# Front of the attention pipeline: shared-weight loads in pieces, extra matmuls on a zero tile in the first trips, and the place of the spectrum products on the vector engine

A Trainium2 kernel in raw Bass, reviewed for correctness before it was run.

## The reference

~~~python
import numpy as np
import jax
import jax.numpy as jnp
def _softmax(x, axis=-1):
    return jax.nn.softmax(x, axis=axis)
def _gelu(x):
    return jax.nn.gelu(x, approximate=True)
def _silu(x):
    return jax.nn.silu(x)
def _sigmoid(x):
    return jax.nn.sigmoid(x)
def _layernorm(x, axis=-1, eps=1e-05):
    m = jnp.mean(x, axis=axis, keepdims=True)
    v = jnp.var(x, axis=axis, keepdims=True)
    return (x - m) / jnp.sqrt(v + eps)
def _scatter_add(tgt, idx, src, axis=0):
    return tgt.at[idx].add(src)
def _segment_sum(src, seg, n):
    return jax.ops.segment_sum(src, seg, n)
kernel_name = 'mk_xattn_ffn_d1_seqx_r8_fab4b9'
def setup_inputs(seed: int=0):
    np.random.seed(seed)
    _w = jnp.asarray
    def _rec_inputs():
        import jax
        import jax.numpy as jnp
        _rk = jax.random.key(seed)
        x = -0.000125 + 0.9999 * jax.random.normal(jax.random.fold_in(_rk, 1), (32, 64, 512), jnp.float32)
        _lenS = 64 - jax.random.randint(jax.random.fold_in(_rk, 7), (32,), 0, max(1, 64 // 4) + 1, jnp.int32)
        _lenS2 = 64 - jax.random.randint(jax.random.fold_in(_rk, 8), (32,), 0, max(1, 64 // 4) + 1, jnp.int32)
        _ctx_4096P = jax.random.normal(jax.random.fold_in(_rk, 11), (32, 16, 512), jnp.float32)
        _ctx_4096c = jax.random.dirichlet(jax.random.fold_in(_rk, 511), 0.3 * jnp.ones((16,), jnp.float32), (32, 64))
        _ctx_4096t = jnp.einsum('bsk,bkd->bsd', _ctx_4096c, _ctx_4096P)
        _ctx_4096t = _ctx_4096t * jax.lax.rsqrt(jnp.mean(jnp.square(_ctx_4096t)) + 1e-12) * 0.953939
        ctx_4096 = -1.52775e-05 + 0.999936 * (_ctx_4096t + 0.3 * jax.random.normal(jax.random.fold_in(_rk, 611), (32, 64, 512), jnp.float32))
        return (x, ctx_4096)
    x, ctx_4096 = _rec_inputs()
    def _L0_xattn_setup():
        import jax, jax.numpy as jnp
        import numpy as np
        H = 8
        C = 2
        def _autocorrelation(Q, K, V):
            B, L, D = Q.shape
            d = D // H
            q = Q.reshape(B, L, H, d).transpose(0, 2, 1, 3)
            k = K.reshape(B, L, H, d).transpose(0, 2, 1, 3)
            v = V.reshape(B, L, H, d).transpose(0, 2, 1, 3)
            qf = jnp.fft.fft(q, axis=2)
            kf = jnp.fft.fft(k, axis=2)
            corr = jnp.fft.ifft(qf * jnp.conj(kf), axis=2).real
            topk = int(C * np.log(L))
            w, idx = jax.lax.top_k(corr.transpose(0, 1, 3, 2), topk)
            w = jax.nn.softmax(w, axis=-1)
            pos = jnp.arange(L)[:, None]
            out = jnp.zeros_like(v)
            for i in range(topk):
                g = jnp.minimum(idx[:, :, None, :, i] + pos, L - 1)
                out = out + w[:, :, None, :, i] * jnp.take_along_axis(v, g, axis=2)
            return out.transpose(0, 2, 1, 3).reshape(B, L, D)
        key = jax.random.key(seed)
        k1, k2, k3 = jax.random.split(key, 3)
        B, L, D = (16, 64, 512)
        Q = jax.random.normal(k1, (B, L, D), dtype=jnp.float32)
        K = jax.random.normal(k2, (B, L, D), dtype=jnp.float32)
        V = jax.random.normal(k3, (B, L, D), dtype=jnp.float32)
        return {'Q': Q, 'K': K, 'V': V}
    _L0_xattn_all = _L0_xattn_setup()
    _L0_xattn_in = {k: v for k, v in _L0_xattn_all.items() if k in ()}
    del _L0_xattn_all
    def _L0_ffn_setup():
        import jax, jax.numpy as jnp
        import numpy as np
        HIDDEN = 512
        MOE_INTER = 128
        SHARED_INTER = 512
        NUM_EXPERTS = 16
        TOP_K = 2
        def _moe_forward(x, gate_w, w_gate_up, w_down, shared_w_gate_up, shared_w_down):
            orig_shape = x.shape
            x2 = x.reshape(-1, orig_shape[-1])
            gu_s = x2 @ shared_w_gate_up.T
            g_s, u_s = jnp.split(gu_s, 2, axis=-1)
            shared_out = jax.nn.silu(g_s) * u_s @ shared_w_down.T
            logits = x2 @ gate_w.T
            probs = jax.nn.softmax(logits, axis=-1)
            topk_vals, topk_idx = jax.lax.top_k(probs, TOP_K)
            topk_vals = topk_vals / jnp.sum(topk_vals, axis=-1, keepdims=True)
            combine = jnp.sum(jax.nn.one_hot(topk_idx, NUM_EXPERTS, dtype=x2.dtype) * topk_vals[..., None], axis=1)
            gu = jnp.einsum('th,eih->eti', x2, w_gate_up)
            g, u = jnp.split(gu, 2, axis=-1)
            act = jax.nn.silu(g) * u
            out_e = jnp.einsum('eti,ehi->eth', act, w_down)
            moe_out = jnp.einsum('eth,te->th', out_e, combine)
            return (moe_out + shared_out).reshape(orig_shape)
        key = jax.random.key(seed)
        ks = jax.random.split(key, 6)
        s = 0.02
        hidden_states = jax.random.normal(ks[0], (2, 256, HIDDEN), dtype=jnp.float32)
        gate_w = jax.random.normal(ks[1], (NUM_EXPERTS, HIDDEN), dtype=jnp.float32) * s
        w_gate_up = jax.random.normal(ks[2], (NUM_EXPERTS, 2 * MOE_INTER, HIDDEN), dtype=jnp.float32) * s
        w_down = jax.random.normal(ks[3], (NUM_EXPERTS, HIDDEN, MOE_INTER), dtype=jnp.float32) * s
        shared_w_gate_up = jax.random.normal(ks[4], (2 * SHARED_INTER, HIDDEN), dtype=jnp.float32) * s
        shared_w_down = jax.random.normal(ks[5], (HIDDEN, SHARED_INTER), dtype=jnp.float32) * s
        return {'hidden_states': hidden_states, 'gate_w': gate_w, 'w_gate_up': w_gate_up, 'w_down': w_down, 'shared_w_gate_up': shared_w_gate_up, 'shared_w_down': shared_w_down}
    _L0_ffn_all = _L0_ffn_setup()
    _L0_ffn_in = {k: v for k, v in _L0_ffn_all.items() if k in ('gate_w', 'w_gate_up', 'w_down', 'shared_w_gate_up', 'shared_w_down')}
    del _L0_ffn_all
    return {'x': x, 'ctx_4096': ctx_4096, 'L0_ffn_gate_w': _L0_ffn_in['gate_w'], 'L0_ffn_w_gate_up': _L0_ffn_in['w_gate_up'], 'L0_ffn_w_down': _L0_ffn_in['w_down'], 'L0_ffn_shared_w_gate_up': _L0_ffn_in['shared_w_gate_up'], 'L0_ffn_shared_w_down': _L0_ffn_in['shared_w_down']}
def reference(x, ctx_4096, L0_ffn_gate_w, L0_ffn_w_gate_up, L0_ffn_w_down, L0_ffn_shared_w_gate_up, L0_ffn_shared_w_down):
    import jax
    import jax.numpy as jnp
    def _L0_xattn_ref(Q, K, V):
        import jax, jax.numpy as jnp
        import numpy as np
        H = 8
        C = 2
        def _autocorrelation(Q, K, V):
            B, L, D = Q.shape
            d = D // H
            q = Q.reshape(B, L, H, d).transpose(0, 2, 1, 3)
            k = K.reshape(B, L, H, d).transpose(0, 2, 1, 3)
            v = V.reshape(B, L, H, d).transpose(0, 2, 1, 3)
            qf = jnp.fft.fft(q, axis=2)
            kf = jnp.fft.fft(k, axis=2)
            corr = jnp.fft.ifft(qf * jnp.conj(kf), axis=2).real
            topk = int(C * np.log(L))
            w, idx = jax.lax.top_k(corr.transpose(0, 1, 3, 2), topk)
            w = jax.nn.softmax(w, axis=-1)
            pos = jnp.arange(L)[:, None]
            out = jnp.zeros_like(v)
            for i in range(topk):
                g = jnp.minimum(idx[:, :, None, :, i] + pos, L - 1)
                out = out + w[:, :, None, :, i] * jnp.take_along_axis(v, g, axis=2)
            return out.transpose(0, 2, 1, 3).reshape(B, L, D)
        return _autocorrelation(Q, K, V)
    def _L0_ffn_ref(hidden_states, gate_w, w_gate_up, w_down, shared_w_gate_up, shared_w_down):
        import jax, jax.numpy as jnp
        import numpy as np
        HIDDEN = 512
        MOE_INTER = 128
        SHARED_INTER = 512
        NUM_EXPERTS = 16
        TOP_K = 2
        def _moe_forward(x, gate_w, w_gate_up, w_down, shared_w_gate_up, shared_w_down):
            orig_shape = x.shape
            x2 = x.reshape(-1, orig_shape[-1])
            gu_s = x2 @ shared_w_gate_up.T
            g_s, u_s = jnp.split(gu_s, 2, axis=-1)
            shared_out = jax.nn.silu(g_s) * u_s @ shared_w_down.T
            logits = x2 @ gate_w.T
            probs = jax.nn.softmax(logits, axis=-1)
            topk_vals, topk_idx = jax.lax.top_k(probs, TOP_K)
            topk_vals = topk_vals / jnp.sum(topk_vals, axis=-1, keepdims=True)
            combine = jnp.sum(jax.nn.one_hot(topk_idx, NUM_EXPERTS, dtype=x2.dtype) * topk_vals[..., None], axis=1)
            gu = jnp.einsum('th,eih->eti', x2, w_gate_up)
            g, u = jnp.split(gu, 2, axis=-1)
            act = jax.nn.silu(g) * u
            out_e = jnp.einsum('eti,ehi->eth', act, w_down)
            moe_out = jnp.einsum('eth,te->th', out_e, combine)
            return (moe_out + shared_out).reshape(orig_shape)
        return _moe_forward(hidden_states, gate_w, w_gate_up, w_down, shared_w_gate_up, shared_w_down)
    x = x + _L0_xattn_ref(_layernorm(x, axis=-1), ctx_4096, ctx_4096)
    x = x + _L0_ffn_ref(_layernorm(x, axis=-1), L0_ffn_gate_w, L0_ffn_w_gate_up, L0_ffn_w_down, L0_ffn_shared_w_gate_up, L0_ffn_shared_w_down)
    return x
_drawn_inputs = setup_inputs
def setup_inputs(seed=0):
    import zlib
    import numpy as np
    out = dict(_drawn_inputs(seed))
    spreads = {}
    factors = {'L0_ffn_gate_w': 4.719,
     'L0_ffn_w_gate_up': 4.378,
     'L0_ffn_w_down': 4.408,
     'L0_ffn_shared_w_gate_up': 2.816,
     'L0_ffn_shared_w_down': 2.808}
    for name, (base, spread) in spreads.items():
        noise = np.random.default_rng([zlib.crc32(name.encode()), seed]).standard_normal(out[name].shape)
        drawn = base * np.exp(spread * noise) if base else spread * noise
        out[name] = jnp.asarray(drawn.astype(out[name].dtype))
    for name, factor in factors.items():
        out[name] = (out[name] * factor).astype(out[name].dtype)
    return out
~~~

## The kernel before

This version passed the check below.

Parts that the change does not touch are left out, as marked.

~~~python
from contextlib import ExitStack
import numpy as np
import concourse.bass as bass
from concourse import mybir
F32 = mybir.dt.float32
F32R = mybir.dt.float32r
I32 = mybir.dt.int32
U32 = mybir.dt.uint32
ALU = mybir.AluOpType
ACT = mybir.ActivationFunctionType
AX = mybir.AxisListType
P = 128
SEQS, L, D = 32, 64, 512
TOKENS = SEQS * L
PAIRS = TOKENS // P
KB = D // P
TOPK = 8
SEGS = 2 * KB
E = 16
INTER = 128
SHARED = 512
SB = SHARED // P
CHOICES = 2
SLOT_TILES = (CHOICES * TOKENS + E * (P - 1)) // P
JW = SLOT_TILES + 1
RING = 4
EXPERT = KB * 2 * INTER + D
DOWN = KB * 2 * INTER
SLOT = 2 * EXPERT
ROWS_LOW, ROWS_HIGH = 4, 8
ROWS = ROWS_LOW + ROWS_HIGH
XG = 6
GROUPS = 4
GT = PAIRS // GROUPS
EPS = 1e-5
EVEN = 96
HALF = 64
TAKEN = -3.0e38
YTILES = 10
YBUFS = YTILES * CHOICES
SPLIT_FIRST = 2
# ... lines 42 to 77 left out
CONSTANTS = [
# ... lines 79 to 84 left out
EARLY = 3 + 4 * P
def constants():
    p = np.arange(P)
    values = {
# ... lines 89 to 92 left out
        "count": np.tile(p, (P, 1)), "tile_edge": np.tile(np.where(np.arange(E) > 0, P * np.arange(E), -1), (P, 1)),
# ... lines 94 to 97 left out
def build(nc, x, ctx, consts, gate, w_experts, sh_gu, sh_down, out):
    with ExitStack() as stack:
        def sb(name, shape, dt=F32):
            return stack.enter_context(nc.sbuf_tensor(name, shape, dt))
        def over(tenants):
            held = ExitStack()
            made = [held.enter_context(nc.sbuf_tensor(n, [P, w], dt)) for n, w, dt in tenants]
# ... lines 105 to 107 left out
        def sem(name):
            sems[name] = stack.enter_context(nc.semaphore(name))
# ... lines 110 to 115 left out
        x2_rows = nc.dram_tensor("x2_rows", [TOKENS, D], F32, kind="Internal").ap()
        x_slots = nc.dram_tensor("x_slots", [SLOT_TILES * P, D], F32, kind="Internal").ap()
        y_rows = nc.dram_tensor("y_rows", [SLOT_TILES * P, D], F32, kind="Internal").ap()
# ... lines 119 to 132 left out
        RAW = KB * 2 * SHARED + SB * D
# ... lines 134 to 148 left out
        xn = silu_sb[:, :]
        ctx_first = [[cut() for _ in range(2)] for _ in range(3)]
        ctx_rest = [cut() for _ in range(3)]
        products_in = [cut(), cut()]
        expz, lagw, lagwT = cut(), cut(), cut()
        out_prod = [cut(), cut()]
# ... lines 155 to 160 left out
        assert SB * P == D and GT == SB
        def tile_of(tensor, p):
            return tensor[:, bass.ds(p * D, D)]
        def act_block(m):
            return sh_act.rearrange("p (t m n) -> p t m n", t=GT, m=SB)[:, :, m]
        raw = [where[:, 0:EXPERT] for where in (x2T, spare)]
        xg = [where[:, EXPERT:EXPERT + D] for where in (x2T, spare)] + [tile_of(x2T, t) for t in range(GT, 2 * GT)]
        assert EXPERT + D <= GT * D and len(xg) == XG
        y_out = [xg_sb[:, i * D:(i + 1) * D] for i in range(2)]
# ... lines 170 to 175 left out
        def row_place(t):
            return t if t < ROWS_LOW else ROWS_LOW + (t - ROWS_LOW) % ROWS_HIGH
        def row_turn(t):
            return 1 if t < ROWS else 2
        def row_buffer(t):
            i = row_place(t)
            return rows_low[:, i * D:(i + 1) * D] if i < ROWS_LOW else shgu_sb[:, (i - ROWS_LOW) * D:(i - ROWS_LOW + 1) * D]
        def slot(e):
            return ring[:, e % RING * SLOT:(e % RING + 1) * SLOT]
        y_in = [x2T[:, i * D:(i + 1) * D] for i in range(2 * GT)]
        y_in += [ring_f32[:, i * D:(i + 1) * D] for i in range(YBUFS - 2 * GT)]
        assert (YBUFS - 2 * GT) * D <= 2 * SLOT
# ... lines 188 to 220 left out
        bank = [stack.enter_context(nc.psum_tensor(f"bank{i}", [P, D], F32)) for i in range(8)]
        ps_rest, ps_in0, ps_in1, ps_corr, ps_T, ps_w0, ps_w1, ps_out = bank
        ps_in, ps_w = (ps_in0, ps_in1), (ps_w0, ps_w1)
        ps_xgT, ps_gu, ps_y, ps_actT = bank[1:3], bank[6:8], bank[3:5], bank[5]
        ps_gate, ps_up, ps_shared = (bank[1], bank[6]), bank[2], (bank[0], bank[5], bank[3], bank[4])
        ps_rank, ps_total = bank[3], bank[4]
        early_loaded, const_loaded = sem("early_loaded"), sem("const_loaded")
        x_loaded, ctx_loaded = [sem("x_loaded0"), sem("x_loaded1")], [sem("ctx_loaded0"), sem("ctx_loaded1")]
        gate_loaded, shgu_loaded, shd_loaded = sem("gate_loaded"), sem("shgu_loaded"), sem("shd_loaded")
        x2_stored = [sem("x2_stored0"), sem("x2_stored1")]
        stats_done = [sem("x_stats_done"), sem("resid_stats_done")]
# ... lines 232 to 236 left out
        ctx_hi_ready, ctx_lo_ready = sem("ctx_hi_ready"), sem("ctx_lo_ready")
        xn_ready, x_spectrum = sem("xn_ready"), sem("x_spectrum")
        ctx_first_psum, ctx_first_ready = sem("ctx_first_psum"), sem("ctx_first_ready")
        ctx_rest_psum, ctx_rest_ready = sem("ctx_rest_psum"), sem("ctx_rest_ready")
        products_ready, corr_psum = sem("products_ready"), sem("corr_psum")
        maxima_ready, top_neg_ready, top_diff_ready = sem("maxima_ready"), sem("top_neg_ready"), sem("top_diff_ready")
        lags_marked, top_exp_ready = sem("lags_marked"), sem("top_exp_ready")
# ... lines 244 to 253 left out
        tables_ready, pos_ready = sem("tables_ready"), sem("pos_ready")
        zeros_ready, slots_zeroed = sem("zeros_ready"), sem("slots_zeroed")
        rows_loaded = [sem(f"rows_loaded{i}") for i in range(ROWS)]
        rows_scattered = [sem(f"rows_scattered{i}") for i in range(ROWS)]
# ... lines 258 to 287 left out
        WEIGHT_BLOCKS = [(i % 2, i // 2) for i in range(2 * SB)]
# ... lines 289 to 301 left out
        def _(sp):
            def load_pair(h, b):
                p = 2 * h + b
                wait(sp, ctx_rest_psum, p - 1)
                wait(sp, stats_done[0], p - 1)
                sp.dma_start(tile_of(resid, p), x[bass.ds(p * P, P), :]).then_inc(x_loaded[b], 16)
                sp.dma_start(ctx_in[b], ctx[bass.ds(p * P, P), :]).then_inc(ctx_loaded[b], 16)
            def iteration(h, b, n):
                if live(n, 2) and n != -2:
                    load_pair(h + 1, b)
                if live(n, -2):
                    p, pb = pair(h, b, -2)
                    sp.wait_ge(x2n_ready, p + 1)
                    sp.dma_start(x2_rows[bass.ds(p * P, P), :], x2n[pb]).then_inc(x2_stored[pb], 16)
                if live(n, 0):
                    for j in range(n * SLOT_TILES // PAIRS, (n + 1) * SLOT_TILES // PAIRS):
                        sp.wait_ge(zeros_ready, 1)
                        sp.dma_start(x_slots[j * P:(j + 1) * P, :], tile_of(x2T, PAIRS - 1)).then_inc(slots_zeroed, 16)
                if n == 2:
                    sp.dma_start(shgu_sb[:, :], sh_gu[:, :]).then_inc(shgu_loaded, 16)
                    sp.dma_start(shd_sb[:, :], sh_down[:, :]).then_inc(shd_loaded, 16)
            sp.dma_start(tile_of(resid, 0), x[0:P, :]).then_inc(x_loaded[0], 16)
            sp.dma_start(const_sb[:, 0:EARLY], consts[:, 0:EARLY]).then_inc(early_loaded, 16)
            sp.dma_start(ctx_in[0], ctx[0:P, :]).then_inc(ctx_loaded[0], 16)
            sp.dma_start(const_sb[:, EARLY:], consts[:, EARLY:]).then_inc(const_loaded, 16)
            sp.dma_start(gate_sb[:, :], gate[:, :]).then_inc(gate_loaded, 16)
            run(iteration)
            for b in range(2):
                sp.wait_ge(x2_stored[b], 16 * PAIRS // 2)
            for t in range(PAIRS):
                if t == ROWS_LOW:
                    sp.wait_ge(sh_up_psum, SB)
                    sp.wait_ge(weights_lo_ready, 2 * SB)
                if t >= ROWS:
                    sp.wait_ge(rows_scattered[row_place(t)], 16 * CHOICES)
                sp.dma_start(row_buffer(t), x2_rows[t * P:(t + 1) * P, :]).then_inc(rows_loaded[row_place(t)], 16)
# ... lines 338 to 350 left out
            with sp.Fori(0, PAIRS) as t:
                sp.wait_ge(y_added, t + 1)
                sp.wait_ge(sh_added, t + 1)
                sp.dma_start(out[bass.ds(t * P, P), :], tile_of(resid, t)).then_inc(out_stored, 16)
            sp.wait_ge(out_stored, 16 * PAIRS)
        @block.tensor
        def _(pe):
            mm = nc.tensor.matmul
            def split_product(ps, a, b, start, stop):
                terms = ((0, 0), (0, 1), (1, 0))
                for n, (i, k) in enumerate(terms):
                    last = mm(ps, a[i], b[k], start=start and n == 0, stop=stop and n == len(terms) - 1)
                return last
            def of_halves(halves, pick):
                return tuple(pick(half) for half in halves)
            def each_sequence(psums, w, data, width):
                for s in range(2):
                    rows = slice(s * HALF, (s + 1) * HALF)
                    last = mm(psums[s][0:width, :], w[rows, 0:width], data[rows, :], start=True, stop=True)
                return last
            def iteration(h, b, n):
                if n == 0:
                    pe.wait_ge(const_loaded, 16)
                    pe.wait_ge(gate_loaded, 16)
                if live(n, 0):
                    pe.wait_ge(products_ready, n + 1)
                    wait(pe, masked, n)
                    for c in range(KB):
                        for s in range(2):
                            at = c * P + s * L
                            last = mm(ps_corr[:, at:at + L], products_in[s][0:EVEN, c * P:(c + 1) * P], C["corr"][0:EVEN, :],
                                      start=True, stop=True)
                    last.then_inc(corr_psum, 1)
                if n == PAIRS:
                    shared_half(0, 0, 0, range(2, KB))
                if live(n, -1):
                    pe.wait_ge(lagw_ready, n)
                    wait(pe, x2T_ready, n - 2)
                    for c in range(KB):
                        cols = slice(c * P, (c + 1) * P)
                        last = nc.tensor.transpose(ps_T[:, cols], lagw[:, cols], C["identity"])
                    last.then_inc(lagwT_psum, 1)
                if n == PAIRS + 1:
                    shared_half(0, 0, 1, range(2, KB))
                    shared_half(0, 1, 0, range(2))
                if n == PAIRS + 2:
                    shared_half(0, 1, 0, range(2, 3))
                if live(n, 1):
                    pe.wait_ge(ctx_lo_ready, n + 2)
                    terms = ((0, 0), (0, 1), (1, 0))
                    for k, (i, j) in enumerate(terms):
                        for s in range(2):
                            rows = slice(s * HALF, (s + 1) * HALF)
                            last = mm(ps_in[s][:, :], matrices_halves[i][rows, 0:P], ctx_halves[j][rows, :],
                                      start=k == 0, stop=k == len(terms) - 1)
                    last.then_inc(ctx_first_psum, 1)
                if n == PAIRS - 1:
                    pe.wait_ge(shgu_loaded, 16)
                    pe.wait_ge(x2T_kept, GT)
                    shared_half(0, 0, 0, range(2))
                if live(n, -1):
                    pe.wait_ge(lagwT_ready, n)
                    wait(pe, out_products_ready, n - 1)
                    each_sequence(ps_w, C["first"], lagwT, P).then_inc(w_first_psum, 1)
                    wait(pe, ctx_rest_ready, min(n + 1, PAIRS))
                    mm(ps_rest[:, :], C["rest"], lagwT, start=True, stop=True).then_inc(w_rest_psum, 1)
                if live(n, -3):
                    pb = (n - 3) % 2
                    pe.wait_ge(x2T_ready, n - 2)
                    wait(pe, resid_ready, min(n - 1, PAIRS))
                    for c in range(KB):
                        last = mm(ps_out[:, 0:E], x2T_tile[pb][:, c * P:(c + 1) * P], gate_sb[:, c * E:(c + 1) * E],
                                  start=c == 0, stop=c == KB - 1)
                    last.then_inc(logits_psum, 1)
                if live(n, 1):
                    pe.wait_ge(xn_ready, n + 2)
                    pe.wait_ge(ctx_first_ready, n + 2)
                    each_sequence(ps_in, C["first"], xn, EVEN).then_inc(x_spectrum, 1)
                    wait(pe, w_rest_ready, n)
                    split_product(ps_rest[:, :], of_halves(matrices_halves, lambda w: w[:, P:2 * P]), ctx_halves,
                                  True, True).then_inc(ctx_rest_psum, 1)
                if n == PAIRS:
                    shared_half(0, 0, 1, range(2))
                if live(n, -1):
# ... lines 435 to 437 left out
                    for s in range(2):
                        mm(ps_out[s * HALF:(s + 1) * HALF, :], C["out_first"], out_prod[s], start=True, stop=False, skip_group_check=True)
                    pe.wait_ge(out_rest_ready, n)
                    mm(ps_out[:, :], C["out_rest"], w_rest, start=False, stop=True, skip_group_check=True).then_inc(out_psum, 1)
                if live(n, -2):
                    pe.wait_ge(x2n_ready, n - 1)
                    wait(pe, lagwT_ready, min(n, PAIRS))
                    for c in range(KB):
                        cols = slice(c * P, (c + 1) * P)
                        last = nc.tensor.transpose(ps_T[:, cols], x2n[n % 2][:, cols], C["identity"])
                    last.then_inc(x2T_psum, 1)
            def shared_tokens(g, c, where=x2T):
                cols = where[:, bass.ds(g * GT * D, GT * D)]
                return cols.rearrange("p (t c n) -> p c t n", t=GT, c=KB)[:, c]
            def shared_half(g, m, part, blocks=range(KB)):
                ps, done, read = ((ps_gate[m % 2], sh_gate_psum, sh_silu), (ps_up, sh_up_psum, sh_act_ready))[part]
                if 0 in blocks:
                    wait(pe, read, g * SB + m + part - 1)
                for c in blocks:
                    col = c * 2 * SHARED + part * SHARED + m * P
                    last = mm(ps[:, :].rearrange("p (t n) -> p t n", t=GT), shgu_sb[:, col:col + P], shared_tokens(g, c),
                              start=c == 0, stop=c == KB - 1)
                if KB - 1 in blocks:
                    last.then_inc(done, 1)
            def shared_down(g, t):
                if t == 0:
                    pe.wait_ge(sh_act_ready, (g + 1) * SB)
                for m in range(SB):
                    last = mm(ps_shared[t][:, :], sh_act[:, (t * SB + m) * P:(t * SB + m + 1) * P],
                              shd_sb[:, m * D:(m + 1) * D], start=m == 0, stop=m == SB - 1)
                last.then_inc(sh_out_psum, 1)
            def split_half(g, m, part):
# ... lines 470 to 497 left out
            def split_down_late(g, t):
                for m in range(SB):
                    split_down_part(g, t, m)
            pe.wait_ge(matrices_lo_ready, 1)
            run(iteration)
            shared_half(0, 1, 0, range(3, KB))
            pe.wait_ge(logits_ready, PAIRS)
            shared_half(0, 1, 1)
            pe.wait_ge(chosen_ready, 1)
            mm(ps_rank[:, 0:PAIRS * E], C["earlier"], chosen_any, start=True, stop=True)
            mm(ps_total[:, 0:PAIRS * E], C["ones"], chosen_any, start=True, stop=True).then_inc(counts_psum, 1)
            shared_half(0, 2, 0)
            shared_half(0, 2, 1)
            shared_half(0, 3, 0)
            shared_half(0, 3, 1)
            pe.wait_ge(shd_loaded, 16)
            shared_down(0, 0)
            shared_down(0, 1)
            pe.wait_ge(pos_ready, 1)
            shared_down(0, 2)
            shared_down(0, 3)
            for i, (part, m) in enumerate(WEIGHT_BLOCKS):
                pe.wait_ge(weights_lo_ready, i + 1)
                split_half(1, m, part)
            def transposes(j):
                pe.wait_ge(xg_loaded[j % XG], 16 * (j // XG + 1))
                wait(pe, xgT_lo_ready, j - 1)
                for c in range(KB):
                    cols = slice(c * P, (c + 1) * P)
                    last = nc.tensor.transpose(ps_xgT[j % 2][:, cols], xg[j % XG][:, cols], C["identity"])
                last.then_inc(xgT_psum, 1)
            def weights_at(j):
# ... lines 530 to 543 left out
            def down(j, at):
                pe.wait_ge(actT_lo_ready, j + 1)
                wait(pe, y_ready, j - 1)
                split_product(ps_y[j % 2][:, :], actT_halves[j % 2], of_expert(at, DOWN, D), True, True).then_inc(expert_tiles, 1)
            pe.wait_ge(down_lo_ready, SB)
            split_down_early(1)
# ... lines 550 to 586 left out
        def _(act):
# ... lines 588 to 596 left out
            def weights_hi(first, last):
                for part, m in WEIGHT_BLOCKS[first:last]:
                    copy(weight_block(shgu_hi, part, m), weight_block(shgu_sb, part, m)).then_inc(weights_hi_ready, 1)
            def iteration(h, b, n):
                if live(n, -3):
# ... lines 602 to 605 left out
                if n == PAIRS + 2:
                    act.wait_ge(x2T_ready, PAIRS)
                    act.wait_ge(slots_zeroed, 16 * SLOT_TILES)
                    copy(tile_of(x2T, PAIRS - 1), x2T_tile[(PAIRS - 1) % 2]).then_inc(x2T_kept, 1)
                if live(n, -1):
                    act.wait_ge(lagwT_psum, n)
                    wait(act, w_rest_psum, n - 1)
                    copy(lagwT, ps_T[:, :]).then_inc(lagwT_ready, 1)
                if live(n, 1):
                    act.wait_ge(ctx_first_psum, n + 2)
                    wait(act, out_products_ready, n - 1)
                    copy(ctx_first[(n + 1) % 3][0], ps_in[0][:, :])
                    copy(ctx_first[(n + 1) % 3][1], ps_in[1][:, :]).then_inc(ctx_first_ready, 1)
                if n == PAIRS + 1:
                    shared_silu(0, 0)
# ... lines 621 to 632 left out
                if live(n, -3):
                    act.wait_ge(logits_psum, n - 2)
                    copy(logits[:, (n - 3) * E:(n - 2) * E], ps_out[:, 0:E]).then_inc(logits_ready, 1)
                if live(n, -2):
                    wait(act, x2T_psum, n - 3)
                    wait(act, x2_stored[n % 2], 16 * ((n - 2) // 2))
                    normalise(1, x2n[n % 2], tile_of(resid, n - 2), n - 2, x2n_ready)
                if live(n, 1):
                    act.wait_ge(ctx_rest_psum, n + 2)
                    wait(act, out_rest_ready, n - 1)
                    copy(ctx_rest[(n + 1) % 3], ps_rest[:, :]).then_inc(ctx_rest_ready, 1)
                if live(n, 2):
                    p = n + 2
                    act.wait_ge(ctx_loaded[p % 2], 16 * (p // 2 + 1))
                    wait(act, ctx_rest_psum, p)
                    copy(ctx_halves[0], ctx_in[p % 2]).then_inc(ctx_hi_ready, 1)
                    wait(act, x_spectrum, p)
                    normalise(0, xn, tile_of(resid, p), p, xn_ready)
                if n == PAIRS - 1:
                    act.wait_ge(shgu_loaded, 16)
                    weights_hi(0, 2)
                if n == PAIRS:
                    weights_hi(2, 5)
                if n == PAIRS + 1:
                    weights_hi(5, 8)
            act.wait_ge(early_loaded, 16)
            copy(matrices_halves[0], C["context"]).then_inc(matrices_hi_ready, 1)
            run(iteration)
            def down_weights_hi(m):
                copy(shd_hi[:, m * D:(m + 1) * D], shd_sb[:, m * D:(m + 1) * D]).then_inc(down_hi_ready, 1)
            def split_tokens_hi(g, tiles=range(GT)):
                for t in tiles:
                    wait(act, sh_up_psum, g * SB if g > 1 else 0)
                    copy(tokens_hi[:, t * D:(t + 1) * D], tile_of(x2T, g * GT + t)).then_inc(tokens_hi_ready, 1)
            def split_act_hi(g, m):
                wait(act, sh_out_psum, g * GT)
# ... lines 669 to 677 left out
                nc.scalar.activation(silu_e[j % 2], ps_gu[j % 2][:, 0:INTER], ACT.Silu).then_inc(silu_ready, 1)
            def expert_act_hi(j):
                act.wait_ge(actT_psum, j + 1)
                if j >= 2:
                    act.wait_ge(expert_tiles, j)
                copy(actT_halves[j % 2][0], ps_actT[:, 0:P]).then_inc(actT_hi_ready, 1)
            def copy_y(j):
                act.wait_ge(expert_tiles, j + 2)
                wait(act, y_stored[j % 2], 16 * (j // 2))
                copy(y_out[j % 2], ps_y[j % 2][:, :]).then_inc(y_ready, 1)
            def first_experts_hi(e):
                act.wait_ge(raw_loaded[e], 16)
                copy(slot(e)[:, 0:EXPERT], raw[e]).then_inc(first_hi, 1)
            shared_silu(0, 1)
            split_tokens_hi(1)
            act.wait_ge(shd_loaded, 16)
            for m in range(SB):
                down_weights_hi(m)
            shared_silu(0, 2)
            shared_silu(0, 3)
            act.wait_ge(route_diff, 1)
            nc.scalar.activation(r_exp[:, :], r_exp[:, :], ACT.Exp).then_inc(route_exp, 1)
            for m in range(SB):
                shared_silu(1, m)
                split_act_hi(1, m)
            all_scattered(act)
            act.wait_ge(sh_out_psum, GT)
            act.wait_ge(down_lo_ready, SB)
            for e in range(SPLIT_FIRST):
                first_experts_hi(e)
            slots_hi(0)
# ... lines 709 to 729 left out
            for m in range(SB):
                shared_silu(3, m)
                split_act_hi(3, m)
        @block.vector
        def _(dve):
            tt, ts, stt = nc.vector.tensor_tensor, nc.vector.tensor_scalar, nc.vector.scalar_tensor_tensor
            def shared_multiply(g, m):
                dve.wait_ge(sh_silu, g * SB + m + 1)
                dve.wait_ge(sh_up_psum, g * SB + m + 1)
                tt(act_block(m), by_tile(ps_up[:, :]), by_tile(silu_sb[:, :]), ALU.mult).then_inc(sh_act_ready, 1)
            def moments(which, src, p):
                nc.vector.bn_stats(stats[which][:, :], src).then_inc(stats_done[which], 1)
                dve.wait_ge(stats_done[which], p + 1)
                apart(dve, dve_passed)
                nc.vector.bn_aggr(meanvar[which][:, :], stats[which][:, :]).then_inc(meanvar_ready[which], 1)
            def iteration(h, b, n):
                if live(n, -2):
                    p = n - 2
                    dve.wait_ge(out_psum, p + 1)
                    tt(tile_of(resid, p), ps_out[:, :], tile_of(resid, p), ALU.add).then_inc(resid_ready, 1)
                    dve.wait_ge(resid_ready, p + 1)
                    apart(dve, dve_passed)
                    moments(1, tile_of(resid, p), p)
                if n == PAIRS + 1:
                    shared_multiply(0, 0)
                lags, tops = segs(ps_corr[:, :]), segs(top_v[:, :])
                if live(n, 0):
                    dve.wait_ge(corr_psum, n + 1)
                    apart(dve, dve_passed)
                    for s in range(SEGS):
                        last = nc.vector.max(tops[:, s], lags[:, s])
                    last.then_inc(maxima_ready, 1)
                if live(n, 2):
                    p = n + 2
                    wait(dve, xn_ready, p)
                    dve.wait_ge(x_loaded[p % 2], 16 * (p // 2 + 1))
                    apart(dve, dve_passed)
                    moments(0, tile_of(resid, p), p)
                if live(n, -1):
                    p = n - 1
                    dve.wait_ge(w_first_psum, p + 1)
                    tt(out_prod[0], ps_w[0][:, :], ctx_first[p % 3][0], ALU.mult)
                    tt(out_prod[1], ps_w[1][:, :], ctx_first[p % 3][1], ALU.mult).then_inc(out_products_ready, 1)
                if live(n, 0):
                    dve.wait_ge(maxima_ready, n + 1)
                    dve.wait_ge(exp_ready, n + 1)
                    apart(dve, dve_passed)
                    for s in range(SEGS):
                        last = nc.vector.match_replace(lags[:, s], tops[:, s], lags[:, s], TAKEN)
                    last.then_inc(lags_marked, 1)
                    dve.wait_ge(top_exp_ready, n + 1)
                    nc.vector.reduce_sum(top_s[:, :], segs(top_e[:, :]), axis=AX.X).then_inc(top_sum_ready, 1)
                    wait(dve, lagwT_psum, n)
                    dve.wait_ge(lags_marked, n + 1)
                    stt(lagw, ps_corr[:, :], TAKEN, expz, ALU.is_equal, ALU.mult).then_inc(masked, 1)
                    dve.wait_ge(top_sum_ready, n + 1)
                    nc.vector.reciprocal(top_r[:, :], top_s[:, :]).then_inc(top_r_ready, 1)
                if live(n, 1):
                    dve.wait_ge(x_spectrum, n + 2)
                    for s in range(2):
                        last = tt(products_in[s][0:EVEN, :], ps_in[s][0:EVEN, :], ctx_first[(n + 1) % 3][s][0:EVEN, :], ALU.mult)
                    last.then_inc(products_ready, 1)
                if n == -2:
                    dve.wait_ge(matrices_hi_ready, 1)
                    tt(matrices_halves[1], C["context"], matrices_halves[0].bitcast(F32), ALU.subtract).then_inc(matrices_lo_ready, 1)
                    dve.wait_ge(ctx_hi_ready, 1)
                    tt(ctx_halves[1], ctx_in[0], ctx_halves[0].bitcast(F32), ALU.subtract).then_inc(ctx_lo_ready, 1)
            run(iteration)
            dve.wait_ge(const_loaded, 16)
            steps = [0]
            def then(ins):
                steps[0] += 1
                ins.then_inc(route_step, 1)
                dve.wait_ge(route_step, steps[0])
            def by_expert(ap):
                return ap.rearrange("p (t e) -> p t e", e=E)
            def expert_major(ap):
# ... lines 807 to 827 left out
            def shared_add(g, t):
                dve.wait_ge(sh_out_psum, g * GT + t + 1)
                dst = tile_of(resid, g * GT + t)
                tt(dst, ps_shared[t][:, :], dst, ALU.add).then_inc(sh_added, 1)
            dve.wait_ge(counts_psum, 1)
            dve.wait_ge(x2_stored[1], 16 * PAIRS // 2)
            totals3, cumul3 = expert_major(totals), expert_major(cumul)
            then(nc.vector.tensor_copy(totals3, by_expert(ps_total[:, 0:PAIRS * E]).rearrange("p t e -> p e t")))
            then(nc.vector.tensor_tensor_scan(cumul, C["ones"][:, 0:1].to_broadcast([P, E * PAIRS]), totals, 0.0, ALU.mult, ALU.add))
            nc.vector.memset(e_before[:, 0:1], 0.0)
            then(nc.vector.tensor_copy(e_before[:, 1:E], cumul3[:, 0:E - 1, PAIRS - 1]))
# ... lines 839 to 841 left out
            then(nc.vector.reduce_sum(e_tiles[:, :], edges, axis=AX.X))
            then(nc.vector.tensor_tensor_scan(e_cum[:, :], C["ones"][:, 0:E], e_tiles[:, :], 0.0, ALU.mult, ALU.add))
            then(tt(e_start[:, :], e_cum[:, :], e_tiles[:, :], ALU.subtract))
            shared_multiply(0, 1)
            then(stt(e_start[:, :], e_start[:, :], float(P), e_before[:, :], ALU.mult, ALU.subtract))
            then(tt(cumul, cumul, totals, ALU.subtract))
            then(tt(cumul3, cumul3, over(e_start[:, :], [P, E, PAIRS], 2), ALU.add))
            then(tt(by_expert(totals), by_expert(ps_rank[:, 0:PAIRS * E]), cumul3.rearrange("p e t -> p t e"), ALU.add))
            pos = pos_f[:, :].rearrange("p (k t) -> p k t", k=CHOICES)
            for k in range(CHOICES):
                then(tt(route_tmp, chosen[k], totals, ALU.mult))
                then(nc.vector.reduce_sum(pos[:, k], by_expert(route_tmp), axis=AX.X))
            nc.vector.tensor_copy(pos_i[:, :], pos_f[:, :]).then_inc(pos_ready, 1)
# ... lines 855 to 864 left out
            then(nc.vector.tensor_scalar(tile_slot[:, :], tile_i[:, :], RING - 1, None, ALU.bitwise_and))
            nc.vector.tensor_scalar(tile_at[:, :], tile_slot[:, :], float(SLOT), None, ALU.mult).then_inc(tables_ready, 1)
            shared_multiply(0, 3)
            def add_result(turn):
                t, k = turn // CHOICES, turn % CHOICES
                dst = tile_of(resid, t)
                if k == 0:
                    dve.wait_ge(y_gathered[t % YTILES], 16 * CHOICES * (t // YTILES + 1))
                    stt(dst, y_in[turn % YBUFS], r_w[:, t:t + 1], dst, ALU.mult, ALU.add).then_inc(y_half_added, 1)
                else:
                    dve.wait_ge(y_half_added, t + 1)
                    stt(dst, y_in[turn % YBUFS], r_w[:, PAIRS + t:PAIRS + t + 1], dst, ALU.mult, ALU.add).then_inc(y_added, 1)
            def add_results(first, last):
                for turn in range(first, last):
# ... lines 879 to 882 left out
            def split_tokens_lo(g, tiles=range(GT)):
                for t in tiles:
                    rest(tile_of(x2T_lo, g * GT + t), tile_of(x2T, g * GT + t), tokens_hi[:, t * D:(t + 1) * D],
                         tokens_lo_ready, tokens_hi_ready, (g - 1) * GT + t + 1)
            def split_act_lo(g, m):
                cols = slice(m * D, (m + 1) * D)
                rest(by_tile(act_halves[1][:, cols]), act_block(m), by_tile(act_halves[0][:, cols]),
                     act_lo_ready, act_hi_ready, (g - 1) * SB + m + 1)
            def slots_lo(j):
# ... lines 892 to 894 left out
            def expert_multiply(j):
                dve.wait_ge(silu_ready, j + 1)
                wait(dve, actT_psum, j - 1)
                tt(act_sb[j % 2], ps_gu[j % 2][:, INTER:2 * INTER], silu_e[j % 2], ALU.mult).then_inc(act_ready, 1)
            def expert_act_lo(j):
                rest(actT_halves[j % 2][1], ps_actT[:, 0:P], actT_halves[j % 2][0], actT_lo_ready, actT_hi_ready, j + 1)
            def down_weights_lo(m):
                cols = slice(m * D, (m + 1) * D)
                rest(shd_lo[:, cols], shd_sb[:, cols], shd_hi[:, cols], down_lo_ready, down_hi_ready, m + 1)
            def first_experts_lo(e):
                hi, lo = (slot(e)[:, half * EXPERT:(half + 1) * EXPERT] for half in range(2))
# ... lines 906 to 912 left out
            then(nc.vector.reciprocal(wts[:, 0], r_sum[:, :]))
            then(tt(wts[:, 1], r_exp[:, :], wts[:, 0], ALU.mult))
            for t in range(GT):
                shared_add(0, t)
# ... lines 917 to 958 left out
        def _(pool):
            def root(which, p):
                tt = nc.gpsimd.tensor_tensor
                pool.wait_ge(meanvar_ready[which], p + 1)
                wait(pool, (xn_ready, x2n_ready)[which], p)
                tt(negmean[which][:, :], meanvar[which][:, 0:1], C["minus_one"], ALU.mult)
                tt(veps[which][:, :], meanvar[which][:, 1:2], C["eps"], ALU.add).then_inc(veps_ready[which], 1)
                pool.wait_ge(veps_ready[which], p + 1)
                tt(rstd[which][:, :], veps[which][:, :], C["minus_half"], ALU.pow).then_inc(root_ready[which], 1)
                pool.wait_ge(root_ready[which], p + 1)
                tt(shift[which][:, :], negmean[which][:, :], rstd[which][:, :], ALU.mult).then_inc(rstd_ready[which], 1)
            def rest(dst, src, hi, done, hi_ready, value):
                pool.wait_ge(hi_ready, value)
# ... lines 972 to 975 left out
            def iteration(h, b, n):
# ... lines 977 to 979 left out
                if live(n, 0):
                    pool.wait_ge(maxima_ready, n + 1)
                    tops = segs(top_v[:, :])
                    tt(top_neg[:, :].unsqueeze(2), tops[:, :, 0:1], C["minus_one"].unsqueeze(1).to_broadcast([P, SEGS, 1]), ALU.mult).then_inc(top_neg_ready, 1)
                    tt(segs(top_e[:, :]), tops, tops[:, :, 0:1].to_broadcast([P, SEGS, TOPK]), ALU.subtract).then_inc(top_diff_ready, 1)
                if live(n, 2):
                    root(0, n + 2)
                if live(n, -3) and n != PAIRS + 2:
                    pool.wait_ge(x2T_ready, n - 2)
                    nc.gpsimd.tensor_copy(tile_of(x2T, n - 3), x2T_tile[(n - 3) % 2]).then_inc(x2T_kept, 1)
                if live(n, -1):
                    pool.wait_ge(w_rest_ready, n)
                    tt(w_rest, w_rest, ctx_rest[(n - 1) % 3], ALU.mult).then_inc(out_rest_ready, 1)
                if live(n, 0):
                    pool.wait_ge(masked, n + 1)
                    pool.wait_ge(top_r_ready, n + 1)
                    w = segs(lagw)
                    tt(w, w, top_r[:, :].unsqueeze(2).to_broadcast([P, SEGS, L]), ALU.mult).then_inc(lagw_ready, 1)
                if live(n, 2) and n != -2:
                    p = n + 2
# ... lines 1000 to 1005 left out
                if n == PAIRS + 1:
                    weights_lo(5, 8)
            nc.gpsimd.memset(tile_of(x2T, PAIRS - 1), 0.0).then_inc(zeros_ready, 1)
            pool.wait_ge(early_loaded, 16)
            run(iteration)
# ... lines 1011 to 1047 left out
def kernel(x, ctx_4096, L0_ffn_gate_w, L0_ffn_w_gate_up, L0_ffn_w_down, L0_ffn_shared_w_gate_up, L0_ffn_shared_w_down):
# ... lines 1049 to 1066 left out
    args = [nc.dram_tensor(n, a.shape, F32, kind="ExternalInput").ap() for n, a in arrays.items()]
    out = nc.dram_tensor("result", (TOKENS, D), F32, kind="ExternalOutput").ap()
# ... lines 1069 to 1072 left out
~~~

## The change

The change smooths the first trips of the pipelined attention loop. The two large shared-FFN weight loads become twelve 512-column loads, one per trip, so they no longer delay the small per-pair loads. The tensor engine runs a few matmuls on the zeroed tile of `x2T` in trips -1 to 2 so that its clock is raised before the real work becomes dense. In trip 0 the vector engine forms the next pair's spectrum products before the rest of the top-k work, so the tensor engine gets them sooner.

~~~diff
--- before.py
+++ after.py
@@ -316,11 +316,14 @@
                 if live(n, 0):
                     for j in range(n * SLOT_TILES // PAIRS, (n + 1) * SLOT_TILES // PAIRS):
                         sp.wait_ge(zeros_ready, 1)
                         sp.dma_start(x_slots[j * P:(j + 1) * P, :], tile_of(x2T, PAIRS - 1)).then_inc(slots_zeroed, 16)
-                if n == 2:
-                    sp.dma_start(shgu_sb[:, :], sh_gu[:, :]).then_inc(shgu_loaded, 16)
-                    sp.dma_start(shd_sb[:, :], sh_down[:, :]).then_inc(shd_loaded, 16)
+                if 2 <= n < 2 + 2 * SB:
+                    cols = slice((n - 2) * D, (n - 1) * D)
+                    sp.dma_start(shgu_sb[:, cols], sh_gu[:, cols]).then_inc(shgu_loaded, 16)
+                if 2 + 2 * SB <= n < 2 + 3 * SB:
+                    cols = slice((n - 2 - 2 * SB) * D, (n - 1 - 2 * SB) * D)
+                    sp.dma_start(shd_sb[:, cols], sh_down[:, cols]).then_inc(shd_loaded, 16)
             sp.dma_start(tile_of(resid, 0), x[0:P, :]).then_inc(x_loaded[0], 16)
             sp.dma_start(const_sb[:, 0:EARLY], consts[:, 0:EARLY]).then_inc(early_loaded, 16)
             sp.dma_start(ctx_in[0], ctx[0:P, :]).then_inc(ctx_loaded[0], 16)
             sp.dma_start(const_sb[:, EARLY:], consts[:, EARLY:]).then_inc(const_loaded, 16)
@@ -371,8 +374,13 @@
             def iteration(h, b, n):
                 if n == 0:
                     pe.wait_ge(const_loaded, 16)
                     pe.wait_ge(gate_loaded, 16)
+                if -1 <= n <= 2:
+                    pe.wait_ge(zeros_ready, 1)
+                    zeros = tile_of(x2T, PAIRS - 1)
+                    for _ in range(4 if n == -1 else 2):
+                        mm(ps_out[:, :], zeros[:, 0:P], zeros, start=True, stop=True)
                 if live(n, 0):
                     pe.wait_ge(products_ready, n + 1)
                     wait(pe, masked, n)
                     for c in range(KB):
@@ -404,9 +412,9 @@
                             last = mm(ps_in[s][:, :], matrices_halves[i][rows, 0:P], ctx_halves[j][rows, :],
                                       start=k == 0, stop=k == len(terms) - 1)
                     last.then_inc(ctx_first_psum, 1)
                 if n == PAIRS - 1:
-                    pe.wait_ge(shgu_loaded, 16)
+                    pe.wait_ge(shgu_loaded, 16 * 2 * SB)
                     pe.wait_ge(x2T_kept, GT)
                     shared_half(0, 0, 0, range(2))
                 if live(n, -1):
                     pe.wait_ge(lagwT_ready, n)
@@ -509,9 +517,9 @@
             shared_half(0, 2, 0)
             shared_half(0, 2, 1)
             shared_half(0, 3, 0)
             shared_half(0, 3, 1)
-            pe.wait_ge(shd_loaded, 16)
+            pe.wait_ge(shd_loaded, 16 * SB)
             shared_down(0, 0)
             shared_down(0, 1)
             pe.wait_ge(pos_ready, 1)
             shared_down(0, 2)
@@ -648,9 +656,9 @@
                     copy(ctx_halves[0], ctx_in[p % 2]).then_inc(ctx_hi_ready, 1)
                     wait(act, x_spectrum, p)
                     normalise(0, xn, tile_of(resid, p), p, xn_ready)
                 if n == PAIRS - 1:
-                    act.wait_ge(shgu_loaded, 16)
+                    act.wait_ge(shgu_loaded, 16 * 2 * SB)
                     weights_hi(0, 2)
                 if n == PAIRS:
                     weights_hi(2, 5)
                 if n == PAIRS + 1:
@@ -689,9 +697,9 @@
                 act.wait_ge(raw_loaded[e], 16)
                 copy(slot(e)[:, 0:EXPERT], raw[e]).then_inc(first_hi, 1)
             shared_silu(0, 1)
             split_tokens_hi(1)
-            act.wait_ge(shd_loaded, 16)
+            act.wait_ge(shd_loaded, 16 * SB)
             for m in range(SB):
                 down_weights_hi(m)
             shared_silu(0, 2)
             shared_silu(0, 3)
@@ -741,8 +749,14 @@
                 nc.vector.bn_stats(stats[which][:, :], src).then_inc(stats_done[which], 1)
                 dve.wait_ge(stats_done[which], p + 1)
                 apart(dve, dve_passed)
                 nc.vector.bn_aggr(meanvar[which][:, :], stats[which][:, :]).then_inc(meanvar_ready[which], 1)
+            def products(n):
+                if live(n, 1):
+                    dve.wait_ge(x_spectrum, n + 2)
+                    for s in range(2):
+                        last = tt(products_in[s][0:EVEN, :], ps_in[s][0:EVEN, :], ctx_first[(n + 1) % 3][s][0:EVEN, :], ALU.mult)
+                    last.then_inc(products_ready, 1)
             def iteration(h, b, n):
                 if live(n, -2):
                     p = n - 2
                     dve.wait_ge(out_psum, p + 1)
@@ -769,8 +783,10 @@
                     p = n - 1
                     dve.wait_ge(w_first_psum, p + 1)
                     tt(out_prod[0], ps_w[0][:, :], ctx_first[p % 3][0], ALU.mult)
                     tt(out_prod[1], ps_w[1][:, :], ctx_first[p % 3][1], ALU.mult).then_inc(out_products_ready, 1)
+                if n == 0:
+                    products(n)
                 if live(n, 0):
                     dve.wait_ge(maxima_ready, n + 1)
                     dve.wait_ge(exp_ready, n + 1)
                     apart(dve, dve_passed)
@@ -783,13 +799,10 @@
                     dve.wait_ge(lags_marked, n + 1)
                     stt(lagw, ps_corr[:, :], TAKEN, expz, ALU.is_equal, ALU.mult).then_inc(masked, 1)
                     dve.wait_ge(top_sum_ready, n + 1)
                     nc.vector.reciprocal(top_r[:, :], top_s[:, :]).then_inc(top_r_ready, 1)
-                if live(n, 1):
-                    dve.wait_ge(x_spectrum, n + 2)
-                    for s in range(2):
-                        last = tt(products_in[s][0:EVEN, :], ps_in[s][0:EVEN, :], ctx_first[(n + 1) % 3][s][0:EVEN, :], ALU.mult)
-                    last.then_inc(products_ready, 1)
+                if n != 0:
+                    products(n)
                 if n == -2:
                     dve.wait_ge(matrices_hi_ready, 1)
                     tt(matrices_halves[1], C["context"], matrices_halves[0].bitcast(F32), ALU.subtract).then_inc(matrices_lo_ready, 1)
                     dve.wait_ge(ctx_hi_ready, 1)
~~~

## The check

The check is the build for the chip, then a run in the instruction-level simulator with its race detector on. The run must end, and the outputs must be finite and agree with the reference within bounds. The ways it can end:

A. it passes
B. a data race: two accesses to the same memory (SBUF, PSUM or DRAM) that nothing orders, a PSUM bank conflict among them
C. a semaphore race: a wait that different increments can meet, or an increment or clear that is not ordered with a wait and can change what the wait sees
D. deadlock or hang: instructions wait on each other for ever, whether the build finds the cycle, the simulator stops, or the run times out
E. NaN or inf turns up in an output or on the way
F. wrong values: finite, but they differ from the reference by more than the check allows
G. a read of memory that was never written or still holds another tile's data, or an access out of bounds
H. the build refuses the kernel: no space, an operand or instruction that the hardware rules do not allow, or a check of the builder such as low-precision accumulation
I. the chip stops the program with an error

## The review, before the run

Conventions first. `live(n, k)` selects pair `n + k`: `products_ready, n + 1` goes with offset 0, and `lagw_ready, n` goes with offset -1. `PAIRS` is 16, `SB` is 4 and `D` is 512.

**Extra matmuls into `ps_out` (least trusted).** The new block runs at the top of the tensor engine's trips -1, 0, 1 and 2. It writes all of `ps_out` with `start=True`, and its only wait is `pe.wait_ge(zeros_ready, 1)`. That wait covers the source tile and says nothing about the destination bank.

The regular users of `ps_out` are these:
- The tensor engine writes the attention output of pair n-1 under `live(n, -1)`, ending in `.then_inc(out_psum, 1)`. The first write is in trip 1, for pair 0.
- The vector engine reads it under `live(n, -2)`: `dve.wait_ge(out_psum, p + 1)`, then `tt(tile_of(resid, p), ps_out[:, :], ...)`, which raises `resid_ready`. The first read is in its trip 2, for pair 0.
- The logits use columns `0:E` from trip 3 on.

In trips -1, 0 and 1 the extra matmuls precede the first real write, so nothing is lost.

Trip 2 differs. The tensor engine ends trip 1 with the `C["out_rest"]` matmul, which raises `out_psum` to 1. The block under `live(1, -2)` is not live, so the next instructions are trip 2's two extra matmuls. `zeros_ready` has been 1 since the start and holds nothing back.

The vector engine may read pair 0's result only after `out_psum` reaches 1. No wait on `resid_ready` stands between that increment and the overwrite. The waits on `products_ready` and `masked` come after the new block. The existing protection, `wait(pe, resid_ready, ...)`, stands further down the trip.

So a tensor-engine write and a vector-engine read of one full bank are unordered. The overwrite probably lands first, since the vector engine must also finish its trip 1. Pair 0 would then get zeros for its attention output. The Trainium skill's PSUM page also says that a matmul with the first flag overwrites, and that different engines touching one bank and quadrant together collide. The race detector should report this before any output is compared.

**Weight loads.** `shgu_sb` has 4096 columns, loaded as 8 pieces in trips 2 to 9, giving 128 = `16 * 2 * SB`. `shd_sb` has 2048 columns, loaded as 4 pieces in trips 10 to 13, giving 64 = `16 * SB`. Each wait asks for the full total, so no partial mix of completions can satisfy it. Both `shgu_loaded` waits and both `shd_loaded` waits shown were raised. The low halves follow `weights_hi_ready` and `down_hi_ready`, so they inherit the order. No wait on the sync engine up to trip 13 needs these weights, so there is no cycle.

**Zero tile.** It is written once by the pool memset before the loop. Its next write is the scalar engine's copy at `n == PAIRS + 2`, after `x2T_ready` reaches `PAIRS`, long after the extra reads. The stores to `x_slots` only read it. The shapes are legal: 128 by 128 stationary, 128 by 512 moving, one bank out.

**Moved products.** In trip 0 `products(0)` waits for `x_spectrum` 2. That needs `ctx_lo_ready`, `ctx_first_ready` and `xn_ready` at 2, none of which needs the top-k steps it now precedes. `products_in` was last read by trip 0's correlation, already covered by `corr_psum`. `ps_in` is rewritten in trip 1 only after `products_ready` 2. All operands start at partition 0. No deadlock or race is visible here.

**Numerics.** Apart from the overwritten bank, no arithmetic changes.

Chances: A 4%, B 88%, C 1%, D 2%, E 0.5%, F 3%, G 0.5%, H 0.5%, I 0.5%.

Forecast: B.

## The result

The version failed with a data race.

~~~text
PsumBankConflict: PSUM bank conflict (core 0): DVE READ(bank7) and the earlier PE WRITE(bank7) both use PSUM bank 7, partitions 0-31, and nothing orders them: the earlier instruction is PE instruction #69 and engine DVE is only synchronized with PE instructions through #67. Two engines may not access one 2048-byte PSUM bank within the same 32-partition quadrant at the same time, reads included and whether or not their bytes overlap (here partitions 0-127 on PE and 0-127 on DVE): the bank is one single-ported RAM per partition and the hardware does not arbitrate. On trn2 the NEFF runs to completion and NRT reports TRAINIUM_NC_ERROR_TYPE_PSUM_COLLISION (NRT_EXEC_COMPLETED_WITH_ERR, code 1004), a colliding read can return corrupted data and a colliding Activation or DVE write is mostly dropped; measured for every pairing of a PE write, an Activation read or write and a DVE read or write in one block, clean across quadrants and across banks. Order the two with a semaphore wait, or put them on different banks. (neuron-cc's scheduler fences such pairs, in a pass concourse does not run; Tile serializes the accesses to each PSUM bank.)
Prior Instruction I-596 :  PE Matmult out=[dt.float32@bank7_set:[[512, 128], [1, 512]]] in=[dt.float32@x2T_set+7680:[[8192, 128], [1, 512]], dt.float32@x2T_set+7680:[[8192, 128], [1, 128]]] start_tensor_calc=True stop_tensor_calc=True tile_size=(128, 128) tile_position=(0, 0) 
Current Instruction I-7808 : DVE TensorTensor wait:S[out_psum]>=1 out=[dt.float32@resid_set:[[8192, 128], [1, 512]]] in=[dt.float32@bank7_set:[[512, 128], [1, 512]], dt.float32@resid_set:[[8192, 128], [1, 512]]] op=AluOpType.add  update:S[resid_ready]++1
~~~

## The repair

A later version passed the same check. Against the failing version:

~~~diff
--- before.py
+++ after.py
@@ -369,19 +369,19 @@
             def each_sequence(psums, w, data, width):
                 for s in range(2):
                     rows = slice(s * HALF, (s + 1) * HALF)
                     last = mm(psums[s][0:width, :], w[rows, 0:width], data[rows, :], start=True, stop=True)
                 return last
             def iteration(h, b, n):
                 if n == 0:
                     pe.wait_ge(const_loaded, 16)
                     pe.wait_ge(gate_loaded, 16)
-                if -1 <= n <= 2:
+                if -1 <= n <= 1:
                     pe.wait_ge(zeros_ready, 1)
                     zeros = tile_of(x2T, PAIRS - 1)
                     for _ in range(4 if n == -1 else 2):
                         mm(ps_out[:, :], zeros[:, 0:P], zeros, start=True, stop=True)
                 if live(n, 0):
                     pe.wait_ge(products_ready, n + 1)
                     wait(pe, masked, n)
                     for c in range(KB):
                         for s in range(2):
~~~

## Why

**The fault.** The lines are the new block at the top of the tensor engine's trip:

`if -1 <= n <= 2:`
`pe.wait_ge(zeros_ready, 1)`
`mm(ps_out[:, :], zeros[:, 0:P], zeros, start=True, stop=True)`

Its only wait covers the source tile. Nothing covers the destination bank, `ps_out`, which is the last entry of `bank` and therefore bank 7.

**Counting to the message.** Matmuls and transposes on the tensor engine, with `live(n, k)` taken as selecting pair `n + k`:
- Trip -1: 4 extra, 6 into `ps_in`, 2 for the spectrum and 3 into `ps_rest`, which makes 15.
- Trip 0: 2 extra, 8 for the correlation and the same 11, which makes 21. The total is 36.
- Trip 1: 2 extra, 8 for the correlation, 4 transposes, 6 into `ps_in`, 2 into `ps_w`, 1 into `ps_rest`, 5 for the next pair and 3 into `ps_out`, which makes 31. The total is 67.

Number 67 is thus the `C["out_rest"]` matmul that ends with `.then_inc(out_psum, 1)`. This assumes that the omitted lines in that block add no matmul. The tool agrees: "engine DVE is only synchronized with PE instructions through #67".

Numbers 68 and 69 are the two extra matmuls of trip 2. The tool names #69, and its operands confirm it: `x2T_set+7680` is 15 × 512, which is `tile_of(x2T, PAIRS - 1)`.

**The other side.** The vector engine's trip 2 runs `dve.wait_ge(out_psum, p + 1)` with p = 0, then `tt(tile_of(resid, p), ps_out[:, :], tile_of(resid, p), ALU.add)`. That is the "Current Instruction", waiting on `S[out_psum]>=1`. Its wait orders it after #67 and says nothing of #68 or #69. The tensor engine does not wait for `resid_ready` before them either. Write and read of one bank are therefore unordered in both directions.

The message calls the matmul the earlier access. In the simulated order the zeros went into the bank before pair 0's result was read.

**The repair.** The one changed line is `if -1 <= n <= 1:`. It removes #68 and #69. The extra matmuls that remain, in trips -1, 0 and 1, all come before #67 in the tensor engine's own program. The vector engine's first read of `ps_out` waits for `out_psum` to reach 1, which #67 raises. Every remaining extra write is thus ordered before that read, and the later real matmuls with `start=True` overwrite its zeros. This is a cure and not a silencing, because the conflicting access no longer exists.

**Unrelated parts.** The piecewise loads of `shgu_sb` and `shd_sb`, the raised waits and the moved `products` call stand unchanged in the version that passed.

**Not settled.** The run stopped at the conflict, so how far the outputs would have been off is not run. Keeping trip 2's matmuls behind a wait on `resid_ready`, or on another free bank, is also not run. Neither is the effect of the extra matmuls on the clock.

## On a chip

Yes, by the code it can do harm on a chip, though it was not run on one. By the code, an overwrite that lands first leaves the vector engine adding zeros in place of pair 0's attention output. By the Trainium skill's page "PSUM — Partial Sum Buffer", accesses that overlap in time on one bank and quadrant raise a collision error and can return wrong data, since the hardware does not arbitrate.

## The review in hindsight

The review forecast B and named the right pair of accesses. The deciding step was to ask what orders the destination of the new matmuls as well as their source: "No wait on `resid_ready` stands between that increment and the overwrite." It also separated trips -1, 0 and 1 from trip 2, and that is the cut the repair makes.

Two supporting remarks do not carry the argument. The review said that the existing `wait(pe, resid_ready, ...)` "stands further down the trip". The shown one is under `live(n, -3)`, which is first live in trip 3, so in trip 2 that one does not run. The left-out lines before the `C["out_first"]` matmuls may hold another wait, which cannot be seen here.

The review also noted, rightly, that the waits on `products_ready` and `masked` come after the new block, but their place does not matter. In trip 2 they ask for 3 and 2. The vector engine raises both values in its trip 1, before the add that reads `ps_out` in its trip 2. Moving the block below them would not have ordered the two.

## What to carry to other kernels

A matmul whose result nobody wants is still a write to its PSUM bank, so check who last filled that bank and whether the reader has finished. A wait on the input operand need not give any order on the output. In a software pipeline, find the first trip in which the bank carries a live result: filler writes placed before the first matmul of that result must still be ordered against any earlier reader of the bank, and those placed after it need a wait on the reader's completion. When a candidate wait is found, work out in which trip the other engine raises that value.
